# Name of the schedule offset for the expert accumulation in a five-engine gated attention and expert-FFN kernel

A Trainium2 kernel in raw Bass, reviewed for correctness before it was run.

## The reference

~~~python
import numpy as np
import jax
import jax.numpy as jnp
def _softmax(x, axis=-1):
    return jax.nn.softmax(x, axis=axis)
def _gelu(x):
    return jax.nn.gelu(x, approximate=True)
def _silu(x):
    return jax.nn.silu(x)
def _sigmoid(x):
    return jax.nn.sigmoid(x)
def _layernorm(x, axis=-1, eps=1e-05):
    m = jnp.mean(x, axis=axis, keepdims=True)
    v = jnp.var(x, axis=axis, keepdims=True)
    return (x - m) / jnp.sqrt(v + eps)
def _scatter_add(tgt, idx, src, axis=0):
    return tgt.at[idx].add(src)
def _segment_sum(src, seg, n):
    return jax.ops.segment_sum(src, seg, n)
kernel_name = 'mk_flamingo_gated_d1_seqx_r4_e62d9c'
def setup_inputs(seed: int=0):
    np.random.seed(seed)
    _w = jnp.asarray
    def _rec_inputs():
        import jax
        import jax.numpy as jnp
        _rk = jax.random.key(seed)
        x = -0.000125 + 0.9999 * jax.random.normal(jax.random.fold_in(_rk, 1), (32, 128, 256), jnp.float32)
        _lenS = 128 - jax.random.randint(jax.random.fold_in(_rk, 7), (32,), 0, max(1, 128 // 4) + 1, jnp.int32)
        _lenS2 = 128 - jax.random.randint(jax.random.fold_in(_rk, 8), (32,), 0, max(1, 128 // 4) + 1, jnp.int32)
        _ctx_1024P = jax.random.normal(jax.random.fold_in(_rk, 11), (32, 16, 256), jnp.float32)
        _ctx_1024c = jax.random.dirichlet(jax.random.fold_in(_rk, 511), 0.3 * jnp.ones((16,), jnp.float32), (32, 128))
        _ctx_1024t = jnp.einsum('bsk,bkd->bsd', _ctx_1024c, _ctx_1024P)
        _ctx_1024t = _ctx_1024t * jax.lax.rsqrt(jnp.mean(jnp.square(_ctx_1024t)) + 1e-12) * 0.953939
        ctx_1024 = -1.52775e-05 + 0.999936 * (_ctx_1024t + 0.3 * jax.random.normal(jax.random.fold_in(_rk, 611), (32, 128, 256), jnp.float32))
        _g = jax.random.normal(jax.random.fold_in(_rk, 9001), (2, 1), jnp.float32)
        _g = jnp.sign(_g) * jnp.maximum(jnp.abs(_g), 1.0) + (_g == 0) * 1.0
        g_xattn = _g[0]
        g_ffn = _g[1]
        return (x, ctx_1024, g_xattn, g_ffn)
    x, ctx_1024, g_xattn, g_ffn = _rec_inputs()
    def _L0_xattn_setup():
        import jax, jax.numpy as jnp
        import numpy as np
        G = 8
        SCALE = 0.125
        RESID = 1.0
        EPS = 1e-05
        key = jax.random.key(seed)
        ks = jax.random.split(key, 9)
        B, C, D = (64, 128, 256)
        s = 0.02
        return {'inp_q': jax.random.normal(ks[0], (B, C, D), jnp.float32), 'inp_k': jax.random.normal(ks[1], (B, C, D), jnp.float32), 'inp_v': jax.random.normal(ks[2], (B, C, D), jnp.float32), 'Wt': jax.random.normal(ks[3], (C, C), jnp.float32) * s, 'Wp': jax.random.normal(ks[4], (C, C), jnp.float32) * s, 'Wg': jax.random.normal(ks[5], (C, C), jnp.float32) * s, 'Wz': jax.random.normal(ks[6], (G, C // G, C // G), jnp.float32) * s, 'gamma': jax.random.normal(ks[7], (C,), jnp.float32), 'beta': jax.random.normal(ks[8], (C,), jnp.float32)}
    _L0_xattn_all = _L0_xattn_setup()
    _L0_xattn_in = {k: v for k, v in _L0_xattn_all.items() if k in ('Wt', 'Wp', 'Wg', 'Wz', 'gamma', 'beta')}
    del _L0_xattn_all
    def _L0_ffn_setup():
        import jax, jax.numpy as jnp
        import numpy as np
        HID = 256
        INTER = 1024
        RDIM = 128
        HEADS = 4
        NUM_EXPERTS = 4096
        NUM_KEYS = 128
        TOPK = 8
        B, T = (2, 512)
        key = jax.random.key(seed)
        ks = jax.random.split(key, 8)
        s = lambda fan_in: 1.0 / np.sqrt(fan_in)
        return {'hidden_states': jax.random.normal(ks[0], (B, T, HID), jnp.float32), 'Wq': jax.random.normal(ks[1], (HEADS * RDIM, HID), jnp.float32) * s(HID), 'keys': jax.random.normal(ks[2], (HEADS, NUM_KEYS, 2, RDIM // 2), jnp.float32) * s(RDIM // 2), 'down_embed': jax.random.normal(ks[3], (NUM_EXPERTS, HID), jnp.float32) * 0.02, 'up_embed': jax.random.normal(ks[4], (NUM_EXPERTS, HID), jnp.float32) * 0.02, 'Wg': jax.random.normal(ks[5], (INTER, HID), jnp.float32) * s(HID), 'Wu': jax.random.normal(ks[6], (INTER, HID), jnp.float32) * s(HID), 'Wd': jax.random.normal(ks[7], (HID, INTER), jnp.float32) * s(INTER)}
    _L0_ffn_all = _L0_ffn_setup()
    _L0_ffn_in = {k: v for k, v in _L0_ffn_all.items() if k in ('Wq', 'keys', 'down_embed', 'up_embed', 'Wg', 'Wu', 'Wd')}
    del _L0_ffn_all
    return {'x': x, 'ctx_1024': ctx_1024, 'g_xattn': g_xattn, 'g_ffn': g_ffn, 'L0_xattn_Wt': _L0_xattn_in['Wt'], 'L0_xattn_Wp': _L0_xattn_in['Wp'], 'L0_xattn_Wg': _L0_xattn_in['Wg'], 'L0_xattn_Wz': _L0_xattn_in['Wz'], 'L0_xattn_gamma': _L0_xattn_in['gamma'], 'L0_xattn_beta': _L0_xattn_in['beta'], 'L0_ffn_Wq': _L0_ffn_in['Wq'], 'L0_ffn_keys': _L0_ffn_in['keys'], 'L0_ffn_down_embed': _L0_ffn_in['down_embed'], 'L0_ffn_up_embed': _L0_ffn_in['up_embed'], 'L0_ffn_Wg': _L0_ffn_in['Wg'], 'L0_ffn_Wu': _L0_ffn_in['Wu'], 'L0_ffn_Wd': _L0_ffn_in['Wd']}
def reference(x, ctx_1024, g_xattn, g_ffn, L0_xattn_Wt, L0_xattn_Wp, L0_xattn_Wg, L0_xattn_Wz, L0_xattn_gamma, L0_xattn_beta, L0_ffn_Wq, L0_ffn_keys, L0_ffn_down_embed, L0_ffn_up_embed, L0_ffn_Wg, L0_ffn_Wu, L0_ffn_Wd):
    import jax
    import jax.numpy as jnp
    def _L0_xattn_ref(inp_q, inp_k, inp_v, Wt, Wp, Wg, Wz, gamma, beta):
        import jax, jax.numpy as jnp
        import numpy as np
        G = 8
        SCALE = 0.125
        RESID = 1.0
        EPS = 1e-05
        b, C, d = inp_v.shape
        cg = C // G
        t = jnp.einsum('oc,bcd->bod', Wt, inp_v)
        p = jnp.einsum('oc,bcd->bod', Wp, inp_q)
        g = jnp.einsum('oc,bcd->bod', Wg, inp_k)
        tg = t.reshape(b, G, cg, d)
        pg = p.reshape(b, G, cg, d)
        gg = g.reshape(b, G, cg, d)
        att = jnp.einsum('bgcd,bgcd->bg', pg, gg) * SCALE
        x = att[:, :, None, None] * tg
        x = jnp.einsum('goc,bgcd->bgod', Wz, x)
        mean = x.mean(axis=(2, 3), keepdims=True)
        var = x.var(axis=(2, 3), keepdims=True)
        xn = (x - mean) / jnp.sqrt(var + EPS)
        xn = xn.reshape(b, C, d) * gamma[None, :, None] + beta[None, :, None]
        return xn + inp_v * RESID
    def _L0_ffn_ref(hidden_states, Wq, keys, down_embed, up_embed, Wg, Wu, Wd):
        import jax, jax.numpy as jnp
        import numpy as np
        HID = 256
        INTER = 1024
        RDIM = 128
        HEADS = 4
        NUM_EXPERTS = 4096
        NUM_KEYS = 128
        TOPK = 8
        B, T = (2, 512)
        b, t, _ = hidden_states.shape
        q = hidden_states @ Wq.T
        q = q.reshape(b, t, 2, HEADS, RDIM // 2)
        q = jnp.transpose(q, (2, 0, 1, 3, 4))
        sim = jnp.einsum('pbthn,hkpn->pbthk', q, keys)
        sx, ix = jax.lax.top_k(sim[0], TOPK)
        sy, iy = jax.lax.top_k(sim[1], TOPK)
        all_scores = (sx[..., :, None] + sy[..., None, :]).reshape(b, t, HEADS, TOPK * TOPK)
        all_indices = (ix[..., :, None] * NUM_KEYS + iy[..., None, :]).reshape(b, t, HEADS, TOPK * TOPK)
        scores, pk = jax.lax.top_k(all_scores, TOPK)
        indices = jnp.take_along_axis(all_indices, pk, axis=-1)
        down = down_embed[indices]
        up = up_embed[indices]
        w = jnp.einsum('btd,bthkd->bthk', hidden_states, down)
        w = jax.nn.silu(w) * jax.nn.softmax(scores, axis=-1)
        experts_states = jnp.einsum('bthk,bthkd->btd', w, up)
        mlp = jax.nn.silu(hidden_states @ Wg.T) * (hidden_states @ Wu.T) @ Wd.T
        return mlp + experts_states
    x = x + jnp.tanh(g_xattn[0]) * _L0_xattn_ref(_layernorm(x, axis=-1), ctx_1024, ctx_1024, L0_xattn_Wt, L0_xattn_Wp, L0_xattn_Wg, L0_xattn_Wz, L0_xattn_gamma, L0_xattn_beta)
    x = x + jnp.tanh(g_ffn[0]) * _L0_ffn_ref(_layernorm(x, axis=-1), L0_ffn_Wq, L0_ffn_keys, L0_ffn_down_embed, L0_ffn_up_embed, L0_ffn_Wg, L0_ffn_Wu, L0_ffn_Wd)
    return x
_drawn_inputs = setup_inputs
def setup_inputs(seed=0):
    import zlib
    import numpy as np
    out = dict(_drawn_inputs(seed))
    spreads = {}
    factors = {'L0_ffn_Wq': 8.0, 'L0_ffn_keys': 8.0, 'L0_ffn_down_embed': 8.0, 'L0_ffn_up_embed': 8.0}
    for name, (base, spread) in spreads.items():
        noise = np.random.default_rng([zlib.crc32(name.encode()), seed]).standard_normal(out[name].shape)
        drawn = base * np.exp(spread * noise) if base else spread * noise
        out[name] = jnp.asarray(drawn.astype(out[name].dtype))
    for name, factor in factors.items():
        out[name] = (out[name] * factor).astype(out[name].dtype)
    return out
~~~

## The kernel before

This version deadlocked:

~~~text
DeadlockException: Deadlock detected!
simulate(): machine quiescent with 48 timeline(s) still parked — deadlock:
  core 0 I-11279: parked on SemWait { wait: SyncWait { sync_type: semaphore, id: 156, ant_name: Some("rows_used"), wait_mode: sem_ge_imm, wait_value: Some(1), wait_reg: None }, receive_overhead_ns: 8 }
  core 0 I-11280: parked on DeviceAcquire { device: Engine { engine: Activation, component: WAIT_STAGE }, role: OTHER, parts: DeviceParts { mask: 65535, mode: 0 } }
  core 0 I-11281: parked on DeviceAcquire { device: Engine { engine: Activation, component: WAIT_STAGE }, role: OTHER, parts: DeviceParts { mask: 65535, mode: 0 } }
  core 0 I-11282: parked on DeviceAcquire { device: Engine { engine: Activation, component: WAIT_STAGE }, role: OTHER, parts: DeviceParts { mask: 65535, mode: 0 } }
  core 0 I-11284: parked on DeviceAcquire { device: Engine { engine: Activation, component: WAIT_STAGE }, role: OTHER, parts: DeviceParts { mask: 65535, mode: 0 } }
  core 0 I-11286: parked on DeviceAcquire { device: Engine { engine: Activation, component: WAIT_STAGE }, role: OTHER, parts: DeviceParts { mask: 65535, mode: 0 } }
  core 0 I-11288: parked on DeviceAcquire { device: Engine { engine: Activation, component: WAIT_STAGE }, role: OTHER, parts: DeviceParts { mask: 65535, mode: 0 } }
  core 0 I-13979: parked on DeviceAcquire { device: Engine { engine: PE, component: WAIT_STAGE }, role: OTHER, parts: DeviceParts { mask: 65535, mode: 0 } }
[cut]
~~~

~~~python
from collections import namedtuple
from contextlib import ExitStack
import concourse.bass as bass
from concourse import mybir
F32 = mybir.dt.float32
BF16 = mybir.dt.bfloat16
I32 = mybir.dt.int32
U16 = mybir.dt.uint16
ALU = mybir.AluOpType
ACT = mybir.ActivationFunctionType
AX_X = mybir.AxisListType.X
P = 128
TOPK = 8
EPS = 1e-5
ATT_SCALE = 0.125
MINUS_GUESS = float(0x5F3759DF - (1 << 22) - (1 << 31))
PAIR = 2
NORM_X, GZ, PRODUCT, COPY_GZ, SUMS, MEANS, SPREAD, VAR, AFFINE, SCALE_Z, RESIDUAL = (
    -28, -28, -26, -26, -24, -23, -21, -21, -19, -18, -17)
NORM_H, TURN, COPY_HT, SIMS, TOPS, PAIRS, EXPS, DECODE, SHARES = -15, -14, -12, (-11, -10), (-9, -8), -6, -5, -5, -2
SILU, WEIGH, DIAG, EXPERTS = 1, 1, 2, 3
UP, UP_SILU, GATE = (-1, 4, 7, 12), 2, 2
DOWN, FINISH = (16, 20), (18, 22)
FOLD = -22
def need(eng, sem, value):
    if value > 0:
        eng.wait_ge(sem, value)
def hold(eng, sem):
    eng.sem_inc(sem, 1)
class Chain:
    def __init__(self, eng, sem, held):
        self.eng, self.sem, self.held = eng, sem, held
        self.n, self.beside = 0, None
    def did(self, instruction):
        instruction.then_inc(self.sem, 1)
        self.n += 1
    def settle(self):
        if self.beside:
            self.beside()
        need(self.eng, self.sem, self.n)
    def settle_apart(self):
        self.settle()
        hold(self.eng, self.held)
def gated_block(nc, x, ctx, attn_w, cols, wq, keys_t, table, last_row, wg_t, wu_t, wd_t,
                consts, iota8, CG, out):
    B, _, D = x.shape
    HEADS = keys_t.shape[1] // 2
    NH2 = 2 * HEADS
    KN = wq.shape[0]
    NKEYS = keys_t.shape[2]
    INTER = wg_t.shape[2]
    KT = D // P
    PARTS = INTER // P
    FILLS = len(UP)
    SLOTS = HEADS * TOPK
    GS = 4
    GROUPS = SLOTS // GS
    EXPERTS = table.shape[0]
    LAST = EXPERTS - 1
    RING = 12
    DIAGS = 4
    X1S = 6
    HS = 3
    SUMS_AT_ONCE = 2
    PAIRS_OF = B // PAIR
    assert GROUPS == PARTS == 8 and B % PAIR == 0 and FILLS * PAIR == PARTS
    BEGIN, END = NORM_X, GROUPS * B + FINISH[1] + 1
    def tile_at(t, place):
        i, rest = divmod(t - place, GROUPS)
        return i if rest == 0 and 0 <= i < B else None
    def part_at(t, later):
        for q in range(FILLS):
            b, rest = divmod(t - UP[q] - later, GROUPS * PAIR)
            if rest == 0 and 0 <= b < PAIRS_OF:
                return b, q
        return None
    def end_at(t, places):
        for k in range(PAIR):
            b, rest = divmod(t - places[k], GROUPS * PAIR)
            if rest == 0 and 0 <= b < PAIRS_OF:
                return PAIR * b + k
        return None
    def group_at(t, later):
        return t - later if 0 <= t - later < GROUPS * B else None
    a_fill = {}
    for t in range(BEGIN, END):
        if part_at(t, 0) is not None:
            a_fill["gate", part_at(t, 0)] = len(a_fill)
        if tile_at(t, TURN) is not None:
            a_fill["turn", tile_at(t, TURN)] = len(a_fill)
    assert len(a_fill) == B + FILLS * PAIRS_OF
    with ExitStack() as stack:
        def sb(name, shape, dt=F32):
            return stack.enter_context(nc.sbuf_tensor(name, shape, dt))
        def bank(name):
            return stack.enter_context(nc.psum_tensor(name, [P, 512], F32))
        def sem(name):
            return stack.enter_context(nc.semaphore(name))
        attn_sb = sb("attn_sb", [P, 4, P])
        wzt_sb = sb("wzt_sb", [P, P])
        cols_sb = sb("cols_sb", [P, 4])
        gains = sb("gains", [P, 2])
        gain_gamma = sb("gain_gamma", [P, 1])
        gain_beta = sb("gain_beta", [P, 1])
        wk_sb = sb("wk_sb", [P, KT, NH2 * NKEYS])
        wg_sb = sb("wg_sb", [P, KT, INTER])
        wu_sb = sb("wu_sb", [P, KT, INTER])
        wd_sb = sb("wd_sb", [P, PARTS, D])
        consts_sb = sb("consts_sb", [P, 2, P])
        iota_sb = sb("iota_sb", [P, TOPK], U16)
        ident = consts_sb[:, 0, :]
        group_mean = consts_sb[:, 1, :]
        wp_attn, wg_attn, wt_attn, wz_attn = (attn_sb[:, k, :] for k in range(4))
        last_sb = sb("last_sb", [P, 2 * D])
        x_sb = sb("x_sb", [P, 2, D])
        ctx_sb = sb("ctx_sb", [P, 2, D])
        x1 = sb("x1", [P, X1S, D])
        h = sb("h", [P, HS, D])
        ht = sb("ht", [P, 2, KT, PAIR * P])
        idx = sb("idx", [P, 2, SLOTS], I32)
        pv = sb("pv", [P, 2, SLOTS + 1])
        dots = sb("dots", [P, HS, SLOTS + 1])
        silu = sb("silu", [P, 2, SLOTS + 1])
        w = sb("w", [P, 2, SLOTS + 1])
        xn = sb("xn", [P, D])
        gz_copy = sb("gz_copy", [P, 2, 2 * D])
        y_sb = sb("y_sb", [P, 2, D])
        att_out = sb("att_out", [P, D])
        products = sb("products", [P, GS, D], BF16)
        last_product = sb("last_product", [P, D], BF16)
        bn = sb("bn", [P, 3, 6])
        mv = sb("mv", [P, 2, 2])
        rowstats = sb("rowstats", [P, 3])
        sc = sb("sc", [P, 32])
        top = sb("top", [P, NH2, TOPK])
        top_ix = sb("top_ix", [P, NH2, TOPK], U16)
        pair_sum = sb("pair_sum", [P, HEADS, TOPK, TOPK])
        best = sb("best", [P, HEADS, TOPK])
        best_ix = sb("best_ix", [P, SLOTS], U16)
        shifted = sb("shifted", [P, HEADS, TOPK])
        expo = sb("expo", [P, HEADS, TOPK])
        rank = sb("rank", [P, NH2 * TOPK], U16)
        onehot = sb("onehot", [P, NH2 * TOPK, TOPK], BF16)
        picked = sb("picked", [P, NH2 * TOPK, TOPK], BF16)
        key_no = sb("key_no", [P, NH2 * TOPK])
        prob = sb("prob", [P, SLOTS])
        clamped = sb("clamped", [P, SLOTS])
        exp_sum = sb("exp_sum", [P, HEADS])
        exp_inv = sb("exp_inv", [P, HEADS])
        rows = sb("rows", [P, RING * GS, 2 * D])
        diag = sb("diag", [P, DIAGS, GS, P])
        diag_last = sb("diag_last", [P, P])
        mlp_m = sb("mlp_m", [P, 2, PARTS, PAIR * P])
        wq_sb = mlp_m[0:KN, 0, :, :].rearrange("p a b -> p (a b)").rearrange("p (a b) -> p a b", b=D)
        keys_sb = mlp_m[0:KN, 1, 0:NH2 * NKEYS // (PAIR * P), :].rearrange("p a b -> p (a b)").rearrange(
            "p (a b) -> p a b", b=NKEYS)
        ps_p = bank("ps_p")
        ps_gz = bank("ps_gz")
        ps_sim = [bank("ps_sim0"), bank("ps_sim1")]
        ps_a = bank("ps_a")
        ps_u = bank("ps_u")
        ps_sum = [bank("ps_sum0"), bank("ps_sum1")]
        STAT = D
        x_loaded = [sem("x_loaded0"), sem("x_loaded1")]
        attn_loaded = sem("attn_loaded")
        cols_loaded = sem("cols_loaded")
        keys_loaded = sem("keys_loaded")
        last_loaded = sem("last_loaded")
        mlp_loaded = sem("mlp_loaded")
        consts_loaded = sem("consts_loaded")
        stored = [sem("stored0"), sem("stored1")]
        gains_ready = sem("gains_ready")
        setup_dve = sem("setup_dve")
        wzt_ps_ready = sem("wzt_ps_ready")
        wzt_ready = sem("wzt_ready")
        wk_ps_ready = sem("wk_ps_ready")
        wk_ready = sem("wk_ready")
        attn_steps = sem("attn_steps")
        ffn_steps = sem("ffn_steps")
        dve_held = sem("dve_held")
        pool_held = sem("pool_held")
        xn_ready = sem("xn_ready")
        gz_ready = sem("gz_ready")
        p_ready = sem("p_ready")
        gz_copied = sem("gz_copied")
        stats_ready = sem("stats_ready")
        avg_ready = sem("avg_ready")
        q_ready = sem("q_ready")
        xc_used = sem("xc_used")
        affine_ready = sem("affine_ready")
        att_ready = sem("att_ready")
        x1_ready = sem("x1_ready")
        h_ready = sem("h_ready")
        s_ready = [sem("s_ready0"), sem("s_ready1")]
        s_taken = [sem("s_taken0"), sem("s_taken1")]
        idx_ready = sem("idx_ready")
        shift_ready = sem("shift_ready")
        exp_ready = sem("exp_ready")
        gathered = [sem(f"gathered{g}") for g in range(RING)]
        dots_ready = sem("dots_ready")
        silu_ready = sem("silu_ready")
        w_ready = sem("w_ready")
        diag_ready = sem("diag_ready")
        rows_cleared = sem("rows_cleared")
        rows_used = sem("rows_used")
        a_ready = sem("a_ready")
        a_taken = sem("a_taken")
        u_ready = sem("u_ready")
        u_taken = sem("u_taken")
        down_ready = sem("down_ready")
        finished = sem("finished")
        block = stack.enter_context(nc.Block())
        def x1_of(i):
            return x1[:, i % X1S, :]
        def sum_of(i):
            return ps_sum[i % SUMS_AT_ONCE][:, 0:D]
        def stat_of(a, b):
            return ps_p[:, STAT + a:STAT + b]
        def mlp_part(b, q):
            return mlp_m[:, b % 2, 2 * q:2 * q + 2, :].rearrange("p a b -> p (a b)")
        @block.sync
        def _(sp):
            def load(i):
                need(sp, xc_used, i - 1)
                sp.dma_start(x_sb[:, i % 2, :], x[i, :, :]).then_inc(x_loaded[i % 2], 16)
                sp.dma_start(ctx_sb[:, i % 2, :], ctx[i, :, :]).then_inc(x_loaded[i % 2], 16)
            def store(i):
                sp.wait_ge(finished, i + 1)
                sp.dma_start(out[i, :, :], x1_of(i)).then_inc(stored[i % 2], 16)
            load(0)
            sp.dma_start(attn_sb[:, :, :], attn_w).then_inc(attn_loaded, 16)
            sp.dma_start(keys_sb, keys_t).then_inc(keys_loaded, 16)
            sp.dma_start(wq_sb, wq).then_inc(keys_loaded, 16)
            load(1)
            sp.dma_start(wg_sb[:, :, :], wg_t).then_inc(mlp_loaded, 16)
            sp.dma_start(wu_sb[:, :, :], wu_t).then_inc(mlp_loaded, 16)
            sp.dma_start(wd_sb[:, :, :], wd_t).then_inc(mlp_loaded, 16)
            sp.dma_start(last_sb[:, :], last_row).then_inc(last_loaded, 16)
            for t in range(BEGIN, END + 2):
                i = tile_at(t, SUMS)
                if i is not None and i + 2 < B:
                    load(i + 2)
                i = end_at(t, FINISH)
                if i is not None:
                    store(i)
            for k in range(2):
                sp.wait_ge(stored[k], 16 * (B // 2))
        @block.gpsimd
        def _(pool):
            for g in range(RING):
                pool.memset(rows[:, GS * g:GS * (g + 1), :], 0.0).then_inc(rows_cleared, 1)
            pool.wait_ge(rows_cleared, RING)
            for c in range(B):
                pool.wait_ge(idx_ready, c + 1)
                for g in range(GROUPS):
                    n = GROUPS * c + g
                    need(pool, rows_used, n - RING + 1)
                    hold(pool, pool_held)
                    for j in range(GS):
                        pool.indirect_dma_start(
                            rows[:, GS * (n % RING) + j, :], None, table,
                            bass.IndirectOffsetOnAxis(ap=idx[:, c % 2, GS * g + j:GS * g + j + 1], axis=0),
                            bounds_check=LAST - 1, oob_is_err=False).then_inc(gathered[n % RING], 16)
        @block.vector
        def _(dve):
            attn_chain = Chain(dve, attn_steps, dve_held)
            ffn_chain = Chain(dve, ffn_steps, dve_held)
            def rsqrt(chain, hv, y, scratch):
                chain.did(dve.tensor_scalar(y.bitcast(I32), hv.bitcast(I32), -0.5, MINUS_GUESS, ALU.mult, ALU.add))
                for k in range(3):
                    chain.settle()
                    chain.did(dve.tensor_scalar(scratch, hv, y, y, ALU.mult, ALU.mult))
                    chain.settle()
                    chain.did(dve.scalar_tensor_tensor(out=y, in0=scratch, scalar=1.5, in1=y, op0=ALU.subtract,
                                                       op1=ALU.mult))
                chain.settle()
            def normed(chain, src, k):
                mean, half_var = mv[:, k, 0:1], sc[:, 8 * k:8 * k + 1]
                rstd = sc[:, 8 * k + 1:8 * k + 2]
                chain.did(dve.bn_stats(bn[:, k, :], src))
                chain.settle_apart()
                chain.did(dve.bn_aggr(mv[:, k, :], bn[:, k, :]))
                chain.settle()
                chain.did(dve.tensor_scalar(half_var, mv[:, k, 1:2], EPS, 0.5, ALU.add, ALU.mult))
                chain.settle()
                rsqrt(chain, half_var, rstd, sc[:, 8 * k + 2:8 * k + 3])
                return mean, rstd
            mean_c, var_c = rowstats[:, 1:2], rowstats[:, 2:3]
            sum_g, mean_g = sc[:, 16:17], sc[:, 17:18]
            dm, q_var, half_att2, half_var_x, rs_x = (sc[:, k:k + 1] for k in range(18, 23))
            scale_x, shift_x = sc[:, 23:24], sc[:, 24:25]
            def norm_x(i):
                dve.wait_ge(x_loaded[i % 2], 32 * (i // 2 + 1))
                mean, rstd = normed(attn_chain, x_sb[:, i % 2, :], 0)
                need(dve, p_ready, i)
                dve.tensor_scalar(xn[:, :], x_sb[:, i % 2, :], mean, rstd, ALU.subtract, ALU.mult).then_inc(xn_ready, 1)
            def z_stats(i):
                dve.wait_ge(gz_copied, i + 1)
                attn_chain.did(dve.bn_stats(bn[:, 2, :], gz_copy[:, i % 2, D:2 * D]))
                need(dve, x1_ready, i - 1)
                dve.scalar_tensor_tensor(out=y_sb[:, i % 2, :], in0=ctx_sb[:, i % 2, :], scalar=gains[:, 0:1],
                                         in1=x_sb[:, i % 2, :], op0=ALU.mult, op1=ALU.add).then_inc(xc_used, 1)
                attn_chain.settle_apart()
                need(dve, avg_ready, 2 * i - 1)
                dve.bn_aggr(rowstats[:, 1:3], bn[:, 2, :]).then_inc(stats_ready, 1)
            def pg_sums(i):
                dve.wait_ge(p_ready, i + 1)
                g = gz_copy[:, i % 2, 0:D]
                dve.tensor_tensor_reduce(g, ps_p[:, 0:D], g, 1.0, 0.0, ALU.mult, ALU.add,
                                         rowstats[:, 0:1]).then_inc(stats_ready, 1)
            def spread_stats(i):
                dve.wait_ge(avg_ready, 2 * i + 1)
                attn_chain.did(dve.tensor_copy(sc[:, 16:18], stat_of(0, 2)))
                attn_chain.settle()
                attn_chain.did(dve.tensor_scalar(dm, mean_c, mean_g, None, ALU.subtract))
                attn_chain.settle()
                dve.scalar_tensor_tensor(out=q_var, in0=dm, scalar=dm, in1=var_c, op0=ALU.mult,
                                         op1=ALU.add).then_inc(q_ready, 1)
                k = (ATT_SCALE * CG) ** 2 / 2
                attn_chain.did(dve.tensor_scalar(half_att2, sum_g, sum_g, k, ALU.mult, ALU.mult))
            def affine(i):
                dve.wait_ge(avg_ready, 2 * i + 2)
                attn_chain.settle()
                attn_chain.did(dve.tensor_scalar(half_var_x, stat_of(2, 3), half_att2, EPS / 2, ALU.mult, ALU.add))
                attn_chain.settle()
                rsqrt(attn_chain, half_var_x, rs_x, sc[:, 25:26])
                dve.tensor_scalar(scale_x, rs_x, sum_g, gain_gamma[:, :], ALU.mult, ALU.mult).then_inc(affine_ready, 1)
                dve.wait_ge(affine_ready, i + 1)
                attn_chain.did(dve.scalar_tensor_tensor(out=shift_x, in0=scale_x, scalar=mean_g, in1=gain_beta[:, :],
                                                        op0=ALU.mult, op1=ALU.subtract))
            def residual(i):
                dve.wait_ge(att_ready, i + 1)
                dve.wait_ge(xc_used, i + 1)
                if i >= X1S:
                    dve.wait_ge(stored[i % 2], 16 * ((i - X1S) // 2 + 1))
                attn_chain.settle()
                dve.scalar_tensor_tensor(out=x1_of(i), in0=y_sb[:, i % 2, :], scalar=shift_x,
                                         in1=att_out[:, :], op0=ALU.subtract, op1=ALU.add).then_inc(x1_ready, 1)
            def norm_h(i):
                dve.wait_ge(x1_ready, i + 1)
                mean, rstd = normed(ffn_chain, x1_of(i), 1)
                dve.tensor_scalar(h[:, i % HS, :], x1_of(i), mean, rstd, ALU.subtract, ALU.mult).then_inc(h_ready, 1)
                dve.wait_ge(h_ready, i + 1)
                ffn_chain.did(dve.tensor_tensor_reduce(last_product[:, :], h[:, i % HS, :], last_sb[:, 0:D], 1.0, 0.0, ALU.mult,
                                                       ALU.add, dots[:, i % HS, 0:1]))
            def sim(ph):
                return ps_sim[ph // HEADS][:, NKEYS * (ph % HEADS):NKEYS * (ph % HEADS + 1)]
            def key_tops(i, f):
                dve.wait_ge(s_ready[f], i + 1)
                hold(dve, dve_held)
                for ph in range(HEADS * f, HEADS * (f + 1)):
                    made = dve.max(top[:, ph, :], sim(ph))
                ffn_chain.did(made)
                ffn_chain.settle_apart()
                for ph in range(HEADS * f, HEADS * (f + 1)):
                    made = dve.max_index(top_ix[:, ph, :], top[:, ph, :], sim(ph))
                made.then_inc(s_taken[f], 1)
            def pair_tops(i):
                ffn_chain.did(dve.tensor_tensor(
                    pair_sum[:, :, :, :],
                    top[:, 0:HEADS, :].unsqueeze(3).broadcast_to([P, HEADS, TOPK, TOPK]),
                    top[:, HEADS:NH2, :].unsqueeze(2).broadcast_to([P, HEADS, TOPK, TOPK]), ALU.add))
                ffn_chain.settle_apart()
                sums = pair_sum[:, :, :, :].rearrange("p h a b -> p h (a b)")
                for hd in range(HEADS):
                    made = dve.max(best[:, hd, :], sums[:, hd, :])
                ffn_chain.did(made)
                ffn_chain.settle_apart()
                for hd in range(HEADS):
                    made = dve.max_index(best_ix[:, TOPK * hd:TOPK * (hd + 1)], best[:, hd, :], sums[:, hd, :])
                ffn_chain.did(made)
                dve.tensor_tensor(shifted[:, :, :], best[:, :, :], best[:, :, 0:1].broadcast_to([P, HEADS, TOPK]),
                                  ALU.subtract).then_inc(shift_ready, 1)
            def decode(i):
                ffn_chain.settle()
                ffn_chain.did(dve.tensor_scalar(rank[:, 0:SLOTS], best_ix[:, :], 3, None, ALU.logical_shift_right))
                ffn_chain.did(dve.tensor_scalar(rank[:, SLOTS:2 * SLOTS], best_ix[:, :], TOPK - 1, None, ALU.bitwise_and))
                ffn_chain.settle()
                ffn_chain.did(dve.tensor_tensor(onehot[:, :, :],
                                            rank[:, :].unsqueeze(2).broadcast_to([P, NH2 * TOPK, TOPK]),
                                            iota_sb[:, :].unsqueeze(1).broadcast_to([P, NH2 * TOPK, TOPK]),
                                            ALU.is_equal))
                ffn_chain.settle()
                dve.wait_ge(s_taken[0], i + 1)
                dve.wait_ge(s_taken[1], i + 1)
                ffn_chain.did(dve.tensor_tensor(picked[:, :, :].rearrange("p (f k) a -> p f k a", k=TOPK),
                                            onehot[:, :, :].rearrange("p (f k) a -> p f k a", k=TOPK),
                                            top_ix[:, :, :].unsqueeze(2).broadcast_to([P, NH2, TOPK, TOPK]),
                                            ALU.mult))
                ffn_chain.settle()
                ffn_chain.did(dve.tensor_reduce(key_no[:, :], picked[:, :, :], AX_X, ALU.add))
                ffn_chain.settle()
                dve.scalar_tensor_tensor(out=idx[:, i % 2, :], in0=key_no[:, 0:SLOTS], scalar=float(NKEYS),
                                         in1=key_no[:, SLOTS:2 * SLOTS], op0=ALU.mult, op1=ALU.add).then_inc(idx_ready, 1)
            def shares(i):
                dve.wait_ge(exp_ready, i + 1)
                ffn_chain.did(dve.tensor_reduce(exp_sum[:, :], expo[:, :, :], AX_X, ALU.add))
                ffn_chain.settle()
                ffn_chain.did(dve.reciprocal(exp_inv[:, :], exp_sum[:, :]))
                ffn_chain.settle()
                ffn_chain.did(dve.tensor_tensor(prob[:, :].rearrange("p (a k) -> p a k", k=TOPK), expo[:, :, :],
                                            exp_inv[:, :].unsqueeze(2).broadcast_to([P, HEADS, TOPK]), ALU.mult))
                ffn_chain.settle()
                dve.wait_ge(idx_ready, i + 1)
                ffn_chain.did(dve.scalar_tensor_tensor(out=clamped[:, :], in0=idx[:, i % 2, :], scalar=float(LAST),
                                                       in1=prob[:, :], op0=ALU.is_ge, op1=ALU.mult))
                ffn_chain.did(dve.scalar_tensor_tensor(out=pv[:, i % 2, 1:SLOTS + 1], in0=idx[:, i % 2, :],
                                                       scalar=float(LAST), in1=prob[:, :], op0=ALU.is_lt, op1=ALU.mult))
                ffn_chain.settle()
                ffn_chain.did(dve.tensor_reduce(pv[:, i % 2, 0:1], clamped[:, :], AX_X, ALU.add))
                ffn_chain.settle()
            def dot(c, s):
                n = GROUPS * c + s // GS
                if s % GS == 0:
                    need(dve, dots_ready, n)
                    if s == 0:
                        dve.wait_ge(ffn_steps, ffn_chain.n)
                    dve.wait_ge(gathered[n % RING], 16 * GS * (n // RING + 1))
                made = dve.tensor_tensor_reduce(products[:, s % GS, :], h[:, c % HS, :], rows[:, GS * (n % RING) + s % GS, 0:D],
                                                1.0, 0.0, ALU.mult, ALU.add, dots[:, c % HS, 1 + s:2 + s])
                if s % GS == GS - 1:
                    made.then_inc(dots_ready, 1)
            def weigh(n):
                c, g = divmod(n, GROUPS)
                a, b = (0 if g == 0 else 1 + GS * g), 1 + GS * (g + 1)
                dve.wait_ge(silu_ready, n + 1)
                dve.tensor_tensor(w[:, c % 2, a:b], silu[:, c % 2, a:b], pv[:, c % 2, a:b], ALU.mult).then_inc(w_ready, 1)
            def gate(b, q):
                dve.wait_ge(u_ready, FILLS * b + q + 1)
                dve.wait_ge(a_taken, a_fill["gate", (b, q)] + 1)
                dve.tensor_tensor(mlp_part(b, q), mlp_part(b, q), ps_u[:, :], ALU.mult).then_inc(u_taken, 1)
            def finish(i):
                dve.wait_ge(rows_used, GROUPS * (i + 1))
                dve.wait_ge(down_ready, i + 1)
                dve.scalar_tensor_tensor(out=x1_of(i), in0=sum_of(i), scalar=gains[:, 1:2], in1=x1_of(i),
                                         op0=ALU.mult, op1=ALU.add).then_inc(finished, 1)
            class Dots:
                def __init__(self, n):
                    self.n, self.s = n, GS if n is None else 0
                def one(self):
                    if self.s < GS:
                        c, g = divmod(self.n, GROUPS)
                        dot(c, GS * g + self.s)
                        self.s += 1
                def rest(self):
                    while self.s < GS:
                        self.one()
                def beside(self, chain, part, *of):
                    chain.beside = self.one
                    part(*of)
                    chain.beside = None
            dve.wait_ge(gains_ready, 1)
            dve.wait_ge(cols_loaded, 16)
            dve.tensor_scalar(gain_gamma[:, :], cols_sb[:, 0:1], gains[:, 0:1], ATT_SCALE * CG, ALU.mult,
                              ALU.mult).then_inc(setup_dve, 1)
            dve.tensor_scalar(gain_beta[:, :], cols_sb[:, 1:2], gains[:, 0:1], None, ALU.mult).then_inc(setup_dve, 1)
            dve.wait_ge(setup_dve, 2)
            for t in range(BEGIN, END):
                of_group = Dots(group_at(t, 0))
                i = tile_at(t, SPREAD)
                if i is not None:
                    of_group.beside(attn_chain, spread_stats, i)
                i = tile_at(t, RESIDUAL)
                if i is not None:
                    residual(i)
                i = tile_at(t, NORM_H)
                if i is not None:
                    if i == 0:
                        dve.wait_ge(last_loaded, 16)
                    of_group.beside(ffn_chain, norm_h, i)
                i = end_at(t, FINISH)
                if i is not None:
                    finish(i)
                for f in range(2):
                    i = tile_at(t, TOPS[f])
                    if i is not None:
                        key_tops(i, f)
                i = tile_at(t, PAIRS)
                if i is not None:
                    of_group.beside(ffn_chain, pair_tops, i)
                i = tile_at(t, DECODE)
                if i is not None:
                    if i == 0:
                        dve.wait_ge(consts_loaded, 32)
                    of_group.beside(ffn_chain, decode, i)
                i = tile_at(t, SHARES)
                if i is not None:
                    of_group.beside(ffn_chain, shares, i)
                i = tile_at(t, NORM_X)
                if i is not None:
                    of_group.beside(attn_chain, norm_x, i)
                i = tile_at(t, SUMS)
                if i is not None:
                    z_stats(i)
                    pg_sums(i)
                i = tile_at(t, AFFINE)
                if i is not None:
                    of_group.beside(attn_chain, affine, i)
                of_group.rest()
                part = part_at(t, GATE)
                if part is not None:
                    gate(*part)
                n = group_at(t, WEIGH)
                if n is not None:
                    weigh(n)
        @block.scalar
        def _(act):
            act.dma_start(cols_sb[:, :], cols).then_inc(cols_loaded, 16)
            act.dma_start(consts_sb[:, :, :], consts).then_inc(consts_loaded, 16)
            act.dma_start(iota_sb[:, :], iota8).then_inc(consts_loaded, 16)
            def copy_gz(i):
                act.wait_ge(gz_ready, i + 1)
                need(act, stats_ready, 2 * i - 2)
                need(act, att_ready, i - 1)
                act.activation(gz_copy[:, i % 2, :], ps_gz[:, :], ACT.Copy).then_inc(gz_copied, 1)
            def scale_z(i):
                act.wait_ge(affine_ready, i + 1)
                need(act, x1_ready, i)
                act.activation(att_out[:, :], gz_copy[:, i % 2, D:2 * D], ACT.Copy, scale=sc[:, 23:24]).then_inc(att_ready, 1)
            def copy_ht(i):
                act.wait_ge(a_ready, a_fill["turn", i] + 1)
                need(act, u_ready, FILLS * (i // PAIR - 1))
                act.activation(ht[:, i // PAIR % 2, :, P * (i % PAIR):P * (i % PAIR + 1)],
                               ps_a[:, 0:D].rearrange("p (k t) -> p k t", k=KT), ACT.Copy).then_inc(a_taken, 1)
            def exps(i):
                act.wait_ge(shift_ready, i + 1)
                act.activation(expo[:, :, :], shifted[:, :, :], ACT.Exp).then_inc(exp_ready, 1)
            def silu_dots(n):
                c, g = divmod(n, GROUPS)
                a, b = (0 if g == 0 else 1 + GS * g), 1 + GS * (g + 1)
                act.wait_ge(dots_ready, n + 1)
                act.activation(silu[:, c % 2, a:b], dots[:, c % HS, a:b], ACT.Silu).then_inc(silu_ready, 1)
            def diags(n):
                c, g = divmod(n, GROUPS)
                act.wait_ge(w_ready, n + 1)
                need(act, rows_used, n + 1 - DIAGS)
                for j in range(0 if g == 0 else 1, GS + 1):
                    made = act.activation(diag[:, n % DIAGS, j - 1, :] if j else diag_last[:, :], ident, ACT.Copy,
                                          scale=w[:, c % 2, GS * g + j:GS * g + j + 1])
                made.then_inc(diag_ready, 1)
            def silu_gate(b, q):
                act.wait_ge(a_ready, a_fill["gate", (b, q)] + 1)
                need(act, down_ready, PAIR * (b - 1))
                act.activation(mlp_part(b, q), ps_a[:, :], ACT.Silu).then_inc(a_taken, 1)
            wk_flat = wk_sb[:, :, :].rearrange("p k n -> p (k n)")
            def copy_wk(q, src):
                act.wait_ge(wk_ps_ready, q + 1)
                act.activation(wk_flat[:, 512 * q:512 * (q + 1)], src[:, :], ACT.Copy).then_inc(wk_ready, 1)
            act.wait_ge(cols_loaded, 16)
            act.activation(gains[:, :], cols_sb[:, 2:4], ACT.Tanh).then_inc(gains_ready, 1)
            act.wait_ge(wzt_ps_ready, 1)
            act.activation(wzt_sb[:, :], ps_sum[0][:, 0:P], ACT.Copy).then_inc(wzt_ready, 1)
            act.wait_ge(consts_loaded, 32)
            for t in range(BEGIN, END):
                n = group_at(t, DIAG)
                if n is not None:
                    diags(n)
                part = part_at(t, UP_SILU)
                if part is not None:
                    silu_gate(*part)
                n = group_at(t, SILU)
                if n is not None:
                    silu_dots(n)
                i = tile_at(t, EXPS)
                if i is not None:
                    exps(i)
                i = tile_at(t, SCALE_Z)
                if i is not None:
                    scale_z(i)
                i = tile_at(t, COPY_GZ)
                if i is not None:
                    copy_gz(i)
                i = tile_at(t, COPY_HT)
                if i is not None:
                    copy_ht(i)
                if t == FOLD + 2:
                    for q, src in enumerate((ps_sim[0], ps_sim[1], ps_a, ps_u)):
                        copy_wk(q, src)
        @block.tensor
        def _(pe):
            def attn_gz(i):
                pe.wait_ge(x_loaded[i % 2], 32 * (i // 2 + 1))
                need(pe, gz_copied, i)
                pe.matmul(ps_gz[:, 0:D], wg_attn, ctx_sb[:, i % 2, :], start=True, stop=True)
                pe.matmul(ps_gz[:, D:2 * D], wzt_sb[:, :], ctx_sb[:, i % 2, :], start=True,
                          stop=True).then_inc(gz_ready, 1)
            def attn_p(i):
                pe.wait_ge(xn_ready, i + 1)
                need(pe, affine_ready, i)
                pe.matmul(ps_p[:, 0:D], wp_attn, xn[:, :], start=True, stop=True).then_inc(p_ready, 1)
            def group_means(i):
                pe.wait_ge(stats_ready, 2 * i + 2)
                pe.matmul(stat_of(0, 2), group_mean, rowstats[:, 0:2], start=True, stop=True).then_inc(avg_ready, 1)
            def group_var(i):
                pe.wait_ge(q_ready, i + 1)
                pe.matmul(stat_of(2, 3), group_mean, sc[:, 19:20], start=True, stop=True).then_inc(avg_ready, 1)
            def turn_h(i):
                pe.wait_ge(h_ready, i + 1)
                need(pe, a_taken, a_fill["turn", i])
                for kt in range(KT):
                    made = pe.transpose(ps_a[:, P * kt:P * (kt + 1)], h[:, i % HS, P * kt:P * (kt + 1)], ident)
                made.then_inc(a_ready, 1)
            def sims(i, f):
                pe.wait_ge(a_taken, a_fill["turn", i] + 1)
                need(pe, s_taken[f], i)
                at = P * (i % PAIR)
                for kt in range(KT):
                    made = pe.matmul(ps_sim[f][:, :], ht[:, i // PAIR % 2, kt, at:at + P], wk_sb[:, kt, 512 * f:512 * (f + 1)],
                                     start=(kt == 0), stop=(kt == KT - 1))
                made.then_inc(s_ready[f], 1)
            def mlp_up(b, q):
                pe.wait_ge(a_taken, a_fill["turn", PAIR * b + PAIR - 1] + 1)
                for of, ready, taken, before, weights_ in (
                        (ps_a, a_ready, a_taken, a_fill["gate", (b, q)], wg_sb),
                        (ps_u, u_ready, u_taken, FILLS * b + q, wu_sb)):
                    need(pe, taken, before)
                    for k in range(2):
                        part = 2 * q + k
                        for kt in range(KT):
                            made = pe.matmul(of[:, PAIR * P * k:PAIR * P * (k + 1)], weights_[:, kt, P * part:P * (part + 1)],
                                             ht[:, b % 2, kt, :], start=(kt == 0), stop=(kt == KT - 1))
                    made.then_inc(ready, 1)
            def mlp_down(i):
                b, k = divmod(i, PAIR)
                pe.wait_ge(u_taken, FILLS * (b + 1))
                for part in range(PARTS):
                    made = pe.matmul(sum_of(i), mlp_m[:, b % 2, part, P * k:P * (k + 1)], wd_sb[:, part, :],
                                     start=False, stop=(part == PARTS - 1))
                made.then_inc(down_ready, 1)
            def experts(n):
                c, g = divmod(n, GROUPS)
                pe.wait_ge(diag_ready, n + 1)
                if g == 0:
                    need(pe, finished, c - SUMS_AT_ONCE + 1)
                for j in range(0 if g == 0 else 1, GS + 1):
                    s = GS * g + j
                    up = last_sb[:, D:2 * D] if s == 0 else rows[:, GS * (n % RING) + j - 1, D:2 * D]
                    made = pe.matmul(sum_of(c), diag[:, n % DIAGS, j - 1, :] if j else diag_last[:, :], up,
                                     start=(s == 0), stop=False)
                made.then_inc(rows_used, 1)
            wk_banks = (ps_sim[0], ps_sim[1], ps_a, ps_u)
            def fold_keys(kt):
                for ph in range(NH2):
                    place = NH2 * kt + ph
                    made = pe.matmul(wk_banks[place // 4][:, NKEYS * (place % 4):NKEYS * (place % 4 + 1)],
                                     wq_sb[:, ph, P * kt:P * (kt + 1)], keys_sb[:, ph, :], start=True, stop=True)
                    if place % 4 == 3:
                        made.then_inc(wk_ps_ready, 1)
            pe.wait_ge(attn_loaded, 16)
            pe.matmul(ps_sum[0][:, 0:P], wt_attn, wz_attn, start=True, stop=True).then_inc(wzt_ps_ready, 1)
            pe.wait_ge(wzt_ready, 1)
            for t in range(BEGIN, END):
                for f in range(2):
                    i = tile_at(t, SIMS[f])
                    if i is not None:
                        if i == 0 and f == 0:
                            pe.wait_ge(wk_ready, 4)
                        sims(i, f)
                n = group_at(t, EXPERTS)
                if n is not None:
                    experts(n)
                i = tile_at(t, GZ)
                if i is not None:
                    attn_gz(i)
                i = end_at(t, DOWN)
                if i is not None:
                    mlp_down(i)
                part = part_at(t, 0)
                if part is not None:
                    if part == (0, 0):
                        pe.wait_ge(mlp_loaded, 48)
                    mlp_up(*part)
                i = tile_at(t, TURN)
                if i is not None:
                    turn_h(i)
                i = tile_at(t, PRODUCT)
                if i is not None:
                    attn_p(i)
                i = tile_at(t, MEANS)
                if i is not None:
                    if i == 0:
                        pe.wait_ge(consts_loaded, 32)
                    group_means(i)
                i = tile_at(t, VAR)
                if i is not None:
                    group_var(i)
                if t == FOLD:
                    pe.wait_ge(keys_loaded, 32)
                    for kt in range(KT):
                        fold_keys(kt)
def kernel(**inputs):
    import numpy as np
    import concourse.bacc as bacc
    from concourse import mybir as _mybir
    from concourse.bass_utils import run_bass_kernel_spmd
    a = {k: np.asarray(v) for k, v in inputs.items()}
    x = a["x"]
    b, c, d = x.shape
    heads, nkeys, _, kn = a["L0_ffn_keys"].shape
    inter = a["L0_ffn_Wg"].shape[0]
    kt = d // c
    cg = a["L0_xattn_Wz"].shape[1]
    table = np.concatenate([a["L0_ffn_down_embed"], a["L0_ffn_up_embed"]], axis=1)
    consts = np.zeros((c, 2, c), np.float32)
    consts[:, 0, :] = np.eye(c, dtype=np.float32)
    consts[:, 1, :] = np.kron(np.eye(c // cg, dtype=np.float32), np.full((cg, cg), 1.0 / cg, np.float32))
    wz_t = np.zeros((c, c), a["L0_xattn_Wz"].dtype)
    for g in range(c // cg):
        wz_t[cg * g:cg * g + cg, cg * g:cg * g + cg] = a["L0_xattn_Wz"][g].T
    laid = [
        ("x", x),
        ("ctx", a["ctx_1024"]),
        ("attn_w", np.stack([a["L0_xattn_Wp"].T, a["L0_xattn_Wg"].T, a["L0_xattn_Wt"], wz_t], axis=1)),
        ("cols", np.stack([a["L0_xattn_gamma"], a["L0_xattn_beta"],
                           np.broadcast_to(a["g_xattn"], (c,)), np.broadcast_to(a["g_ffn"], (c,))], axis=1)),
        ("wq", a["L0_ffn_Wq"].reshape(2 * heads, kn, d).transpose(1, 0, 2)),
        ("keys_t", a["L0_ffn_keys"].transpose(3, 2, 0, 1).reshape(kn, 2 * heads, nkeys)),
        ("table", table),
        ("last_row", np.broadcast_to(table[-1], (c, 2 * d))),
        ("wg_t", a["L0_ffn_Wg"].T.reshape(kt, c, inter).transpose(1, 0, 2)),
        ("wu_t", a["L0_ffn_Wu"].T.reshape(kt, c, inter).transpose(1, 0, 2)),
        ("wd_t", a["L0_ffn_Wd"].T.reshape(inter // c, c, d).transpose(1, 0, 2)),
        ("consts", consts),
        ("iota8", np.tile(np.arange(8, dtype=np.uint16), (c, 1))),
    ]
    nc = bacc.Bacc("TRN2", target_bir_lowering=False, num_devices=1)
    arrays, args = {}, []
    for name, value in laid:
        value = np.ascontiguousarray(value)
        arrays[f"in_{name}"] = value
        args.append(nc.dram_tensor(f"in_{name}", value.shape, _mybir.dt.from_np(value.dtype), kind="ExternalInput").ap())
    args.append(cg)
    args.append(nc.dram_tensor("out_y", x.shape, _mybir.dt.float32, kind="ExternalOutput").ap())
    gated_block(nc, *args)
    return run_bass_kernel_spmd(nc, [arrays], core_ids=[0]).results[0]["out_y"]
~~~

## The change

The kernel pipelines 32 token tiles over five engines with hand-written semaphores: grouped attention, product-key expert lookup, gathered expert rows and a gated MLP worked in tile pairs. The table's row count is held in a local `EXPERTS` inside `gated_block`, which hid the module-level step offset of the same name. The change calls the offset `MERGE`, so the TensorEngine issues `experts(n)` three steps after the dots of group n. That supplies the `rows_used` increments that ScalarE, Pool and VectorE wait for.

~~~diff
--- before.py
+++ after.py
@@ -17,9 +17,9 @@
 PAIR = 2
 NORM_X, GZ, PRODUCT, COPY_GZ, SUMS, MEANS, SPREAD, VAR, AFFINE, SCALE_Z, RESIDUAL = (
     -28, -28, -26, -26, -24, -23, -21, -21, -19, -18, -17)
 NORM_H, TURN, COPY_HT, SIMS, TOPS, PAIRS, EXPS, DECODE, SHARES = -15, -14, -12, (-11, -10), (-9, -8), -6, -5, -5, -2
-SILU, WEIGH, DIAG, EXPERTS = 1, 1, 2, 3
+SILU, WEIGH, DIAG, MERGE = 1, 1, 2, 3
 UP, UP_SILU, GATE = (-1, 4, 7, 12), 2, 2
 DOWN, FINISH = (16, 20), (18, 22)
 FOLD = -22
 def need(eng, sem, value):
@@ -655,9 +655,9 @@
                     if i is not None:
                         if i == 0 and f == 0:
                             pe.wait_ge(wk_ready, 4)
                         sims(i, f)
-                n = group_at(t, EXPERTS)
+                n = group_at(t, MERGE)
                 if n is not None:
                     experts(n)
                 i = tile_at(t, GZ)
                 if i is not None:
~~~

## The check

The check is the build for the chip, then a run in the instruction-level simulator with its race detector on. The run must end, and the outputs must be finite and agree with the reference within bounds. The ways it can end:

A. it passes
B. a data race: two accesses to the same memory (SBUF, PSUM or DRAM) that nothing orders, a PSUM bank conflict among them
C. a semaphore race: a wait that different increments can meet, or an increment or clear that is not ordered with a wait and can change what the wait sees
D. deadlock or hang: instructions wait on each other for ever, whether the build finds the cycle, the simulator stops, or the run times out
E. NaN or inf turns up in an output or on the way
F. wrong values: finite, but they differ from the reference by more than the check allows
G. a read of memory that was never written or still holds another tile's data, or an access out of bounds
H. the build refuses the kernel: no space, an operand or instruction that the hardware rules do not allow, or a check of the builder such as low-precision accumulation
I. the chip stops the program with an error

## The review, before the run

**The change.** Before it, `group_at(t, EXPERTS)` used 4096, so `experts` was never issued and `rows_used` stayed at 0. With `MERGE = 3`, n runs 0..255 at t = 3..258, inside END = 279. The local `EXPERTS` now only feeds `LAST`.

**Deadlock.** For group n:
- dots run on DVE at t = n, and silu on ACT at n+1;
- `weigh` is last on DVE at n+1, and diags run on ACT at n+2;
- experts run on PE at n+3.

Pool's refill of group n needs experts(n-12), PE step n-9. `diags(n)` needs experts(n-4), PE step n-1. Same-step waits run one way: DVE on ACT (`gate`, `weigh`), PE on ACT (`a_taken` at t≡4), PE on DVE (`q_ready`). ACT never waits on the same step of PE or DVE. No cycle found.

**PSUM sums.** `start=(s == 0)` opens the bank for tile c. `mlp_down(i)` follows at 8i+16 (even) or 8i+12 (odd), after the last experts at 8i+10. Reuse waits `need(pe, finished, c - SUMS_AT_ONCE + 1)`. For even c that finish is at DVE step 8c+2, before PE step 8c+3. Safe.

**ps_a, ps_u, ps_sim, ps_p.** Fills and takes keep one order, each take two steps later. The smallest ps_a gap is two steps. The unguarded first `turn_h(0)` is ordered after `copy_wk` through `att_ready`, `x1_ready` and `h_ready`. Statistics in ps_p are protected by `affine_ready` and `q_ready`.

**Rings.** `rows` reuse follows `rows_used`, which follows both the dots and the matmuls. `idx[c%2]` is rewritten at 8c+11, after DVE waited for all gathers at 8c+7. `diag`, `diag_last`, `h`, `ht`, `mlp_m`, `gz_copy`, `y_sb` and `att_out` each have a wait covering the last reader.

**Load semaphores.** `load(i+2)` waits for `xc_used`, after both DVE and PE passed their `x_loaded` wait. Each `gathered` slot has its own semaphore, refilled only after its wait. Setup semaphores are waited at their full totals.

**Store semaphores, the least trusted place.** `residual(i)` waits `stored[i % 2]` for `16 * ((i - X1S) // 2 + 1)`, meaning store(i-6). Store(i-4) uses the same semaphore.
- Even i: finish(i-4) is at DVE step 8i-14, after residual(i) at 8i-17. Store(i-4) cannot start before the wait has passed.
- Odd i: finish(i-4) is at 8i-18, one step before the wait. For i = 7, finish(3) is at t = 38 and residual(7) at t = 39.

So `store(3)` may be issued before DVE waits for `stored[1] >= 16`. SP waits only for `finished` before issuing a store, and no earlier DVE wait on `stored[1]` covers store(1). No wait on `stored[1]` orders the increments of store(1) and store(3), so if nothing else does, either might meet that wait. The pattern repeats for odd i from 7 to 31 in the DVE steps.

The Trainium skill's "DMA: Bandwidth & Descriptors" page says completion is not FIFO per issuing engine, and that a later DMA's increments can fill an earlier DMA's count. The guarded bytes are the x1 slot that `residual` overwrites. About sixteen steps separate the stores, so simulated values should still be right. A happens-before check can object all the same. The deadlocked version never reached a store.

**Shapes, initialisation, numerics.** SBUF use is about 196 KB per partition. Rows are zeroed before gathers skip large indices; those slots get zero weight and `last_row` takes their share. The bit-trick rsqrt flips sign three times and ends positive. Group variance, folded keys, bf16 key numbers up to 127 and the MLP layouts agree with the reference. Top-8 near-ties are a small risk.

**Build.** `experts` is newly emitted, but uses the same fp32 matmul form, with [128,128] by [128,256] operands.

Chances: A 0.39, B 0.06, C 0.45, D 0.03, E 0.01, F 0.03, G 0.01, H 0.01, I 0.01.

Forecast: C

## The result

The version failed with a semaphore race.

~~~text
SemaphoreRace: DVE (I-10806) waits for semaphore $109 stored1 >= 208, which can be met by SP (I-204) (incremented it to 208) and also by SP (I-208) (incremented it to 224): on hardware the wait may pass after either.
~~~

## The repair

A later version passed the same check. Against the failing version:

~~~diff
--- before.py
+++ after.py
@@ -168,7 +168,7 @@
         last_loaded = sem("last_loaded")
         mlp_loaded = sem("mlp_loaded")
         consts_loaded = sem("consts_loaded")
-        stored = [sem("stored0"), sem("stored1")]
+        stored = [sem(f"stored{k}") for k in range(X1S)]
         gains_ready = sem("gains_ready")
         setup_dve = sem("setup_dve")
         wzt_ps_ready = sem("wzt_ps_ready")
@@ -226,7 +226,7 @@
                 sp.dma_start(ctx_sb[:, i % 2, :], ctx[i, :, :]).then_inc(x_loaded[i % 2], 16)
             def store(i):
                 sp.wait_ge(finished, i + 1)
-                sp.dma_start(out[i, :, :], x1_of(i)).then_inc(stored[i % 2], 16)
+                sp.dma_start(out[i, :, :], x1_of(i)).then_inc(stored[i % X1S], 16)
             load(0)
             sp.dma_start(attn_sb[:, :, :], attn_w).then_inc(attn_loaded, 16)
             sp.dma_start(keys_sb, keys_t).then_inc(keys_loaded, 16)
@@ -243,8 +243,8 @@
                 i = end_at(t, FINISH)
                 if i is not None:
                     store(i)
-            for k in range(2):
-                sp.wait_ge(stored[k], 16 * (B // 2))
+            for k in range(X1S):
+                sp.wait_ge(stored[k], 16 * len(range(k, B, X1S)))
         @block.gpsimd
         def _(pool):
             for g in range(RING):
@@ -332,7 +332,7 @@
                 dve.wait_ge(att_ready, i + 1)
                 dve.wait_ge(xc_used, i + 1)
                 if i >= X1S:
-                    dve.wait_ge(stored[i % 2], 16 * ((i - X1S) // 2 + 1))
+                    dve.wait_ge(stored[i % X1S], 16 * (i // X1S))
                 attn_chain.settle()
                 dve.scalar_tensor_tensor(out=x1_of(i), in0=y_sb[:, i % 2, :], scalar=shift_x,
                                          in1=att_out[:, :], op0=ALU.subtract, op1=ALU.add).then_inc(x1_ready, 1)
~~~

## Which parts matter

Each of these was run through the same check:

- only the part of the repair at lines 229 to 229 (from `sp.dma_start(out[i, :, :], x1_of(i)).then_inc(stored[i % 2], 16)`) of the failing version: was refused by the build ("IndexError: list index out of range /   line 734, in kernel: gated_block(nc, *args) /   line 221, in gated_block: @block.sync")
- only the part of the repair at lines 246 to 247 (from `for k in range(2):`) of the failing version: was refused by the build ("IndexError: list index out of range /   line 734, in kernel: gated_block(nc, *args) /   line 221, in gated_block: @block.sync")
- only the part of the repair at lines 335 to 335 (from `dve.wait_ge(stored[i % 2], 16 * ((i - X1S) // 2 + 1))`) of the failing version: was refused by the build ("IndexError: list index out of range /   line 734, in kernel: gated_block(nc, *args) /   line 264, in gated_block: @block.vector")
- the repair without its part at lines 171 to 171 (from `stored = [sem("stored0"), sem("stored1")]`) of the failing version: was refused by the build ("IndexError: list index out of range /   line 734, in kernel: gated_block(nc, *args) /   line 221, in gated_block: @block.sync")
- the repair without its part at lines 229 to 229 (from `sp.dma_start(out[i, :, :], x1_of(i)).then_inc(stored[i % 2], 16)`) of the failing version: deadlocked ("DeadlockException: Deadlock detected! / simulate(): machine quiescent with 40 timeline(s) still parked — deadlock: /   core 0 I-1019: parked on SemWait { wait: SyncWait { sync_type: semaphore, id: 140, ant_name: Some("idx_ready"), wait_mode: sem_ge_imm, wait_value: Some(8), wait_reg: None }, receive_overhead_ns: 8 }")
- the repair without its part at lines 246 to 247 (from `for k in range(2):`) of the failing version: deadlocked ("DeadlockException: Deadlock detected! / simulate(): machine quiescent with 5 timeline(s) still parked — deadlock: /   core 0 I-16944: parked on SemWait { wait: SyncWait { sync_type: semaphore, id: 97, ant_name: Some("barrier_Pool_Activation_PE_DVE_SP_release"), wait_mode: sem_ge_imm, wait_value: Some(1), wait_reg: None }, receive_overhead_ns: 4 }")

## Why

**The lines.** Two semaphores serve six `x1` slots. `store(i)` ends with `.then_inc(stored[i % 2], 16)`. `residual(i)` overwrites the slot that store(i-6) reads, so it waits `dve.wait_ge(stored[i % 2], 16 * ((i - X1S) // 2 + 1))`. Store(i-4) increments the same semaphore.

**The arithmetic of the message.** 208 is 16 × 13. On `stored1` the index must be odd and (i - 6) // 2 must be 12, so the waiter is residual(31). Odd stores run 1, 3, 5 and so on. The 13th is store(25), which brings the count to 208. The 14th is store(27), which brings it to 224. Tiles 25 and 31 share x1 slot 1; store(27) reads slot 3.

**The order.** An odd tile i = 2b+1 finishes at DVE step 16b + 22, so finish(27) is at step 230. Residual(31) is at 8 × 31 - 17 = 231. DVE therefore increments `finished` for tile 27 one step before it reaches the wait. SP's store waits only for `finished`, so store(27) may already be in flight. Nothing makes store(27) wait for store(25), and no earlier DVE wait on `stored1` reaches 208. Either store's increment can satisfy the wait.

For even i, finish(i-4) is at 8i - 14, after residual(i) at 8i - 17. Store(i-4) cannot be issued before that wait has passed, so `stored0` is safe.

**The origin.** The `MERGE` rename did not create this; all these lines stood in the version before. There `rows_used` was never incremented, so `finish` could not pass `dve.wait_ge(rows_used, GROUPS * (i + 1))` and no store was issued. The repair leaves the rename alone.

**The repair.** One semaphore per slot makes store(i-6) number i // 6 on `stored[i % X1S]`, which matches `16 * (i // X1S)`. The next increment there is store(i), which needs finish(i), which follows residual(i) on DVE. Only one increment can meet the wait. This cures the fault: the wait now names the store that reads the slot.

**The parts.** The four edits hang together.
- Without line 171 the build fails with `IndexError: list index out of range`. Each of the other three alone fails the same way.
- Without line 229 only `stored[0]` and `stored[1]` are incremented. In DVE's code residual(8), at step 47, stands before decode(7), at step 51. Residual(8) waits for `stored[2]`, which no line raises. Pool is parked on `idx_ready` at 8, which decode(7) would have supplied.
- Without lines 246–247 SP, after its last store, waits for 256 on `stored[0]`, which now ends at 96. The barrier release that another timeline is parked on does not come.
- Without line 335 residual(8) would wait for `stored[0]` at 32. That is store(6), whose finish is at DVE step 66, after residual(8) at step 47, so DVE would wait for itself (not run).

**Not settled.** By the same count every odd i from 7 to 31 has finish(i-4) one step before its wait. Why the tool named the last of them is not shown. Nor is it shown whether the failing version's values were right.

## On a chip

It could do harm: the Trainium skill's "DMA: Bandwidth & Descriptors" page says a DMA's up to 16 engines finish independently and that two DMAs in flight on one semaphore can fill each other's count. From 192, eight engines done with both stores and eight with neither give 208, and `residual(31)` could overwrite slot 1 while store(25) still reads it, spoiling `out[25]`. By the code the two stores are released 16 steps apart, so it would take a very late store; no chip run is shown.

## The review in hindsight

The review was right on the class, and the `stored[1]` wait in `residual` that it worked on is the one the tool named, at another tile. The step that decided it was "Odd i: finish(i-4) is at 8i-18, one step before the wait." It set the DVE step of the later increment's release against the DVE step of the wait, separately for each parity, and so cleared `stored0` and condemned `stored1`.

It also checked that SP waits only for `finished`, and that no earlier wait on `stored[1]` covered the older store. Its example was residual(7); the tool reported the wait for 208, which is residual(31). The line "The pattern repeats for odd i from 7 to 31" covers it.

It still left A at 0.39, close behind C at 0.45, although its own text had found two increments that might meet one wait. Its remark that "simulated values should still be right" rests on the sixteen-step gap and is not shown by any run.

## What to carry to other kernels

When a ring of N slots is guarded by fewer than N DMA completion semaphores, find the next increment of the same semaphore after the awaited one, and check that it cannot be issued before the wait has passed, or that its issuer has waited for the awaited one. Do this for each residue of the index: here paired finishing at uneven offsets made even tiles safe and left the odd tile 31 unsafe. One semaphore per slot was the repair here, where the next increment follows the reuse wait; the declaration, the increment, the reuse wait and the final drain must change together. After a change that clears a deadlock, review the code that the blocked run never reached.
